# Row norm, convolution, gating and max-shifted softmax attention over image pixels

A Trainium2 kernel in raw Bass, and a series of changes to it. Each change is traced through the code, then its result is given.

For each of two batches the kernel normalises and convolves the image, gates and projects it, and splits queries and keys into high and low fp16 parts. Attention then runs over 18 blocks of 512 queries, each against 36 pairs of 128-key groups. TensorE's `scores` fills PSUM banks 0 to 3, ScalarE's `exponentials` moves them into the 12-slot ring `E`, and `weigh` accumulates the values in banks 6 and 7, while `max_scores` and VectorE's `reduce_max` find a later block's maxima through banks 4 and 5. From pair 3 on, odd pairs have their queries' negated maxima written into PSUM by `seed` and added onto by matmuls that carry no start. Gpsimd sums one half of the exponentials, and hand-counted semaphores such as `s_ready`, `e_ready`, `adda_free` and `pv_summed` order all engines.

## The inputs

The reference program's inputs, by name, type and shape:

~~~text
x: float32 [2, 64, 96, 96]
L0_conv_n1_g: float32 [64]
L0_conv_n1_b: float32 [64]
L0_conv_w3: float32 [64, 1, 3, 3]
L0_conv_b3: float32 [64]
L0_conv_w5: float32 [64, 1, 5, 5]
L0_conv_b5: float32 [64]
L0_conv_w7: float32 [64, 1, 7, 7]
L0_conv_b7: float32 [64]
L0_conv_gate_w: float32 [64, 64]
L0_conv_gate_b: float32 [64]
L0_conv_proj_w: float32 [64, 64]
L0_conv_proj_b: float32 [64]
L0_conv_n2_g: float32 [64]
L0_conv_n2_b: float32 [64]
L0_conv_q_w: float32 [64, 64]
L0_conv_q_b: float32 [64]
L0_conv_k_w: float32 [64, 64]
L0_conv_k_b: float32 [64]
L0_conv_v_w: float32 [64, 64]
L0_conv_v_b: float32 [64]
~~~

## The kernel

This version passes the check below. Parts that the changes do not touch are left out, as marked.

~~~python
from contextlib import ExitStack
import numpy as np
import concourse.bass as bass
from concourse import mybir
F32 = mybir.dt.float32
F16 = mybir.dt.float16
ALU = mybir.AluOpType
ACT = mybir.ActivationFunctionType
AX = mybir.AxisListType
RMAX = bass.bass_isa.ReduceOp.max
B, C, H, W = 2, 64, 96, 96
P = 128
N = H * W
HR = H // 2
NHALF = HR * W
EPS = 1e-5
CH = 512
HCH = CH // 2
NCH = NHALF // CH
NBLK = N // CH
NPAIR = N // (2 * P)
NQT = CH // P
NVIS = NQT * NCH
GP = 4
NG = NPAIR // GP
NSLOT = 12
H_ACT, H_DVE = 2, 3
KW = 7
PAD = KW // 2
WINDOWS, GRP = 4, 32
WROWS = H // WINDOWS
WIN = WROWS + 2 * PAD
BIAS_ROW = WIN
XW = W + 2 * PAD
GROUPS, COLS = 4, 4
NK = C // GROUPS
NSET = NK // COLS
WN = WINDOWS * W
TAP_COLS = NK * KW
BAND_ROWS = 4
BAND_GROUPS = WROWS // BAND_ROWS
K_ROWS = KW + 1
AHEAD = 4
ROW_SUMS = 12
LASTS = NBLK - 1
DUMP_AFTER = (8, 9, 11, 12, 14, 15, 17, 18, 20, 21, 23, 25, 27, 29, 31, 33, 35, 35)
NDUMP = len(DUMP_AFTER)
DUMPS_SUMMED = 6
RECS = 8
SEEDED = (0, 1)
QK_TOP = 2.0 ** 14
ROUNDING = 1.0 + 2.0 ** -10
ONE = 2.0 ** 14
M_ROW = 1.0 / (ONE * 64)
def program(nc, x, x_rows, conv_w, per_row, per_channel, matrices, matrices_t, out):
    with ExitStack() as ctx:
        def sb(name, shape, dt=F32):
            return ctx.enter_context(nc.sbuf_tensor(name, shape, dt))
        def sem(name):
            return ctx.enter_context(nc.semaphore(name))
        def flat(t):
            return t.rearrange("p a b -> p (a b)")
        f_dram = nc.dram_tensor("f_scratch", (B, C, N), F32, kind="Internal").ap()
# ... lines 64 to 73 left out
        WG, WP, WV, WQ, WK = range(5)
# ... lines 75 to 79 left out
        N_XR, N_BANDS = B * NK * WINDOWS * XW, TAP_COLS * WROWS
        N_E, N_Q = NSLOT * 2 * CH, NHALF
# ... lines 82 to 84 left out
        E = arena[:, 0:N_E].rearrange("p (t s c) -> p t s c", s=NSLOT, t=2)
        QQ = arena[:, N_E:N_E + N_Q].bitcast(F16).rearrange("p (h n) -> p h n", h=2)
        KK = arena[:, N_E + N_Q:N_E + 2 * N_Q].bitcast(F16).rearrange("p (h n) -> p h n", h=2)
# ... lines 88 to 90 left out
        N_QS = 2 * 3 * CH // 2
        QS = arena2[:, 0:N_QS].bitcast(F16).rearrange("p (s k c) -> p s k c", s=2, k=3)
        accA = arena2[:, N_QS:N_QS + 2 * CH].rearrange("p (s c) -> p s c", s=2)
        accB = arena2[:, N_QS + 2 * CH:N_QS + 3 * CH]
        N_SHIFT, N_W = WROWS * GRP, GROUPS * TAP_COLS
# ... lines 96 to 113 left out
        QM = sb("QM", [P, 2, CH], F16)
# ... lines 115 to 127 left out
        V = vals[:].rearrange("p (t h c) -> p t h c", h=2, c=C)
        T = E[:, 0, 0:4, :]
        gs = E[:, 1, 0:4, :]
        QH, QL, KH, KL = QQ[:, 0, :], QQ[:, 1, :], KK[:, 0, :], KK[:, 1, :]
        ps = ctx.enter_context(nc.psum_tensor("ps", [P, 8, CH], F32))
        S_BANK, MX_BANK, ACC_BANK = 0, 4, 6
        SUM_BANK = MX_BANK
        GS_PAIRS = 4
        STAT_BANK = 3
        STAT1_BANK = (7, 3)
        PROJ_BANK = 2
# ... lines 139 to 214 left out
        QK_CHUNKS = [(0, 0)] + [(1, c) for c in range(NCH)] + [(0, c) for c in range(1, NCH)]
        ITEMS = QK_CHUNKS + [(2, g) for g in range(NCH)]
        LOOK = 3
        LATE = 2
        ITEM_BANK = (2, 3, 6)
        FIRST_MX = (0, 4)
        def looks_after(i):
            each = len(ITEMS) - LOOK - LATE
            return range(min(max(0, i - LOOK), each) * NVIS // each, min(max(0, i + 1 - LOOK), each) * NVIS // each)
        BESIDE = 2 * NSET - 2
        def conv_bank(s):
            return 4 if s >= BESIDE else 4 * (s % 2)
        def blk(b, j):
            return NBLK * b + j
        def slot_of(par, p):
            return (NPAIR * par + p) % NSLOT
        def is_seeded(b, p):
            return b in SEEDED and p % 2 == 1 and p >= 3
        SEEDS = sum(is_seeded(SEEDED[0], p) for p in range(NPAIR))
        def seeds_before(b, j, p):
            return SEEDS * (NBLK * SEEDED.index(b) + j) + sum(is_seeded(b, q) for q in range(p))
        def pair0(b, j):
            return NPAIR * blk(b, j)
        def dumps_before(b, j, g):
            return 16 * (NDUMP // 2 * (LASTS * b + j) + g // 2)
        block = ctx.enter_context(nc.Block())
        @block.sync
        def _(sp):
            def load_x(b):
                for h in (0, 1):
                    sp.dma_start(xs[C * h:C * h + C, :], x[b, :, h * NHALF:(h + 1) * NHALF]).then_inc(x_ready, 16)
            def load_rows(b):
                for q in range(NSET):
                    at = slice(COLS * q, COLS * q + COLS)
                    sp.dma_start(xr[:, b, at, :, :], x_rows[b, :, at, :, :]).then_inc(xr_in[b][q], 16)
            def put_convolved(b, q):
                s = NSET * b + q
                sp.wait_ge(conv_out, s + 1)
                for h in range(COLS):
                    sp.dma_start(f_dram[b].rearrange("(h g q) (r n) -> q h r g n", h=COLS, g=GROUPS, r=WROWS)[q, h],
                                 evac[GRP * h:GRP * h + WROWS, s % 2, :, :]).then_inc(f_out[s % 2], 16)
            def written(s):
                sp.wait_ge(f_out[s % 2], 16 * COLS * (s // 2 + 1))
            def get_convolved(b, q):
                for half in (0, 1):
                    sp.dma_start(f[C * half + q:C * half + C:NSET, :], f_dram[b, q:C:NSET, half * NHALF:(half + 1) * NHALF]
                                 ).then_inc(f_in, 16)
# ... lines 262 to 283 left out
            for q in range(NSET - 1):
                put_convolved(1, q)
            def stage_queries(at, half):
                for part, of in ((0, QH), (1, QL)):
                    for h in (0, 1):
                        sp.dma_start(QS[C * h:C * h + C, half, part, :], of[C * half:C * half + C, bass.ds(at, CH)]
                                     ).then_inc(qs_in[half], 16)
            def stage_max_queries(at, half):
                for h in (0, 1):
                    sp.dma_start(QM[C * h:C * h + C, half, :], QH[C * half:C * half + C, bass.ds(at, CH)]
                                 ).then_inc(qm_in[half], 16)
            def first_queries(b):
                sp.wait_ge(hi_ready, 2 * NCH * b + 1)
# ... lines 297 to 301 left out
                stage_queries(0, 0)
            def pixels(at, half, h):
                return bass.ds(at + half * NHALF + h * HCH, HCH)
            def attend(b, i, par, store, queries=True, max_queries=True):
                n = blk(b, 2 * i + par)
                here, after, before = i * CH, (i + 1) * CH, (i - 1) * CH
                if not isinstance(i, int):
                    here, after, before = sp.snap(here), sp.snap(after), sp.snap(before)
                if queries:
                    if not (b == 0 and par == 0 and isinstance(i, int) and i == 0):
                        sp.wait_ge(s_ready, NPAIR * n)
                    stage_queries(after if par else here, 1 - par)
                if max_queries:
                    sp.wait_ge(mx_ready, NVIS * (n + 1))
                    stage_max_queries(after, par)
                if not (b == 0 and isinstance(i, int) and i == 0):
                    sp.wait_ge(o_ready, n)
                for h in (1, 0):
                    sp.dma_start(xst[C * h:C * h + C, par, :], x1[C * par:C * par + C, bass.ds(here + h * HCH, HCH)]
                                 ).then_inc(xst_ready[par], 16)
                if store:
                    store_out(b, i - 1, before, par)
            def store_out(b, i, at, par):
                sp.wait_ge(o_ready, blk(b, 2 * i + par) + 2)
                for h in (0, 1):
                    sp.dma_start(out[b, :, pixels(at, par, h)], ot[C * h:C * h + C, par, :]
                                 ).then_inc(o_stored[par], 16)
# ... lines 329 to 349 left out
            for par in (0, 1):
                sp.wait_ge(o_stored[par], 32 * (B * NBLK // 2 + 1))
        @block.gpsimd
        def _(pool):
            band = shifts[0:K_ROWS, :, :]
            nc.gpsimd.memset(band, 0.0).then_inc(pool_step, 1)
            nc.gpsimd.memset(ident[:], 0.0).then_inc(pool_step, 1)
            nc.gpsimd.memset(ones[:], 1.0).then_inc(const_ready, 1)
            nc.gpsimd.memset(flat(wT[:]), 0.0).then_inc(const_ready, 1)
            nc.gpsimd.memset(flat(wnat), 0.0).then_inc(const_ready, 1)
            pool.wait_ge(pool_step, 2)
            nc.gpsimd.affine_select(out=band, in_=band, compare_op=ALU.not_equal, fill=1.0, base=0,
                                    pattern=[[-1, WROWS], [1, GRP]], channel_multiplier=-1).then_inc(pool_step, 1)
            pool.wait_ge(pool_step, 3)
            nc.gpsimd.affine_select(out=band, in_=band, compare_op=ALU.is_ge, fill=0.0, base=KW - 1,
                                    pattern=[[0, WROWS], [0, GRP]], channel_multiplier=-1).then_inc(pool_step, 1)
            pool.wait_ge(pool_step, 4)
            last = shifts[0:K_ROWS, :, BIAS_ROW]
            nc.gpsimd.affine_select(out=last, in_=last, compare_op=ALU.not_equal, fill=1.0, base=-KW,
                                    pattern=[[0, WROWS]], channel_multiplier=1).then_inc(shifts_ready, 1)
            pool.wait_ge(shifts_ready, 1)
            nc.gpsimd.affine_select(out=ident[:], in_=ident[:], compare_op=ALU.not_equal, fill=1.0, base=0,
                                    pattern=[[-1, P]], channel_multiplier=1).then_inc(const_ready, 1)
            nc.gpsimd.memset(one16[:], ONE).then_inc(const_ready, 1)
            nc.gpsimd.sem_inc(adda_free, NSLOT)
            pool.wait_ge(wstat_ready, 1)
            nc.gpsimd.partition_all_reduce(wmax[:], wstat[:], P, RMAX).then_inc(wmax_ready, 1)
            pool.wait_ge(core_ready, 1)
            for k in range(NSET):
                for e, w in enumerate((0, WINDOWS - 1)):
                    pool.wait_ge(rows_scaled, NK + COLS * (k + 1))
                    at = xr[:, 1, COLS * k:COLS * k + COLS, w, PAD:PAD + W]
                    nc.gpsimd.tensor_tensor(at, at, edges[:, e:e + 1].unsqueeze(2).to_broadcast([P, COLS, W]), ALU.mult
                                            ).then_inc(xr_ready, 1)
            def add_a(n, p):
                e = E[:, 0, slot_of(n % 2, p), :]
                pool.wait_ge(e_ready, NPAIR * n + p + 2)
                pool.wait_ge(adda_free, NSLOT + NPAIR * n + p)
                nc.gpsimd.tensor_tensor(accA[:, n % 2, :], accA[:, n % 2, :], e, ALU.add).then_inc(adda_free, 1)
            def first_a(n):
                pool.wait_ge(e_ready, NPAIR * n + 3)
                nc.gpsimd.tensor_tensor(accA[:, n % 2, :], E[:, 0, slot_of(n % 2, 0), :], E[:, 0, slot_of(n % 2, 1), :],
                                        ALU.add).then_inc(adda_free, 2)
            def dump(b, j, g):
                n, k = blk(b, j), g % 2
                at = slot_of(n % 2, 2 * g)
                pool.wait_ge(e_ready, NPAIR * n + 2 * g + 3)
                if g >= 2:
                    pool.wait_ge(dumped[k], dumps_before(b, j, g))
                    pool.dma_start(accD[:, k, :], E[:, 1, at:at + 2, :].rearrange("p s c -> p (s c)"), accum_op=ALU.add
                                   ).then_inc(dumped[k], 16)
                else:
                    if n:
                        pool.wait_ge(accb_out, n)
                    pool.dma_start(accD[:, k, :], E[:, 1, at:at + 2, :].rearrange("p s c -> p (s c)")).then_inc(dumped[k], 16)
            def total(n):
                pool.wait_ge(adda_free, NSLOT + NPAIR * (n + 1))
                pool.wait_ge(accb_out, n + 1)
                if n:
                    pool.wait_ge(rs_ready, n)
                nc.gpsimd.tensor_tensor(accS[:], accA[:, n % 2, :], accB[:], ALU.add).then_inc(sum_ready, 1)
            def fill_source(n):
                pool.wait_ge(m_ready, n + 1)
                nc.gpsimd.tensor_scalar(mseed[:, n % 2, :], QS[:, n % 2, 2, :], ONE * C, None, ALU.mult).then_inc(mseed_ready, 1)
            def attend(b, j):
                n = blk(b, j)
                fill_source(n)
                first_a(n)
                for p in range(2, NPAIR):
                    add_a(n, p)
                    if j < LASTS:
                        for g in range(NDUMP):
                            if DUMP_AFTER[g] == p:
                                dump(b, j, g)
                    if j and p == DUMPS_SUMMED + 2:
                        total(n - 1)
                    if j and p == 33:
                        pool.wait_ge(rec_ready, RECS * n)
                        pool.wait_ge(pv_summed, 2 * n)
                        nc.gpsimd.tensor_tensor(pvt[:], pvt[:], rec[:], ALU.mult).then_inc(norm_done, 1)
            for b in range(B):
                for c in range(NCH):
                    pool.wait_ge(sig_ready, NCH * b + c + 1)
                    at = f[:, c * CH:(c + 1) * CH]
                    nc.gpsimd.tensor_tensor(at, at, gs[:, c % 3, :], ALU.mult).then_inc(fg_ready, 1)
                pool.wait_ge(spread_ready, b + 1)
                nc.gpsimd.partition_all_reduce(reach[:], spread[:], P, RMAX).then_inc(reach_ready, 1)
                for c, (which, chunk) in enumerate(QK_CHUNKS):
                    n = 2 * NCH * b + c
                    cols = slice(chunk * CH, (chunk + 1) * CH)
                    hi, lo = ((QH, QL), (KH, KL))[which]
                    pool.wait_ge(t_ready, n + 1)
                    pool.wait_ge(hi_ready, n + 1)
                    nc.gpsimd.tensor_tensor(lo[:, cols], T[:, c % 4, :], hi[:, cols], ALU.subtract).then_inc(lo_ready, 1)
                for j in range(NBLK):
                    attend(b, j)
                if b + 1 < B:
                    total(blk(b, NBLK - 1))
        @block.scalar
        def _(act):
            act.sem_inc(e_ready, 1)
            def exponentials(n, p):
                m = NPAIR * n + p
                buf = p % 2
                act.wait_ge(s_ready, m + 1)
                act.wait_ge(pv_free, m + 1)
                act.wait_ge(adda_free, m + 1)
                if m >= NSLOT:
                    was, q = divmod(m - NSLOT, NPAIR)
                    b, j = divmod(was, NBLK)
                    if j < LASTS:
                        act.wait_ge(dumped[q // 2 % 2], dumps_before(b, j, q // 2) + 16)
                    else:
                        act.wait_ge(addb_free, NPAIR * b + q + 1)
                nc.scalar.activation(E[:, :, slot_of(n % 2, p), :],
                                     ps[:, S_BANK + 2 * buf:S_BANK + 2 * buf + 2, :],
                                     ACT.Exp, scale=bnd[:, 6:7]).then_inc(e_ready, 1)
            def move_pv(n):
                act.wait_ge(pv_free, NSLOT + NPAIR * (n + 1))
                if n:
                    act.wait_ge(pv_summed, 2 * n)
                nc.scalar.activation(flat(pvc[:]), ps[:, ACC_BANK, :], ACT.Copy).then_inc(acc_copied, 1)
            def turn_pv(n):
                act.wait_ge(acc_free, n + 1)
                for h in (0, 1):
                    nc.scalar.activation(pvx[C * h:C * h + C, :], pvc[C - C * h:2 * C - C * h, h, :], ACT.Copy).then_inc(pv_turned, 1)
            def copy_row_sums(n, bank):
                act.wait_ge(rs_ready, n + 1)
                if n:
                    act.wait_ge(rec_ready, RECS * n)
                nc.scalar.activation(rsum[:], ps[:, bank, 0:HCH], ACT.Copy).then_inc(rs_copied, 1)
            def widen_maxima(n):
                act.wait_ge(m4_done, n + 1)
                if n:
                    act.wait_ge(mb_ready, n)
                nc.scalar.activation(negm[:], m4[:].unsqueeze(2).to_broadcast([P, NQT, P]), ACT.Copy, scale=-M_ROW
                                     ).then_inc(nm_ready, 1)
            def place_maxima(n):
                act.wait_ge(mb_ready, n + 1)
                nc.scalar.activation(QS[:, n % 2, 2, :], ps[:, S_BANK, :], ACT.Copy).then_inc(m_ready, 1)
            def seed(b, j, p):
                n = blk(b, j)
                act.wait_ge(mseed_ready, n + 1)
                act.wait_ge(e_ready, NPAIR * n + p)
                nc.scalar.activation(ps[:, S_BANK + 2:S_BANK + 4, :], mseed[:, n % 2, :].unsqueeze(1).to_broadcast([P, 2, CH]), ACT.Copy
                                     ).then_inc(seeded, 1)
            def attend(b, j):
                n = blk(b, j)
                for p in range(NPAIR):
                    exponentials(n, p)
                    if p == ROW_SUMS + 3 and j:
                        copy_row_sums(n - 1, S_BANK)
                    if p + 2 < NPAIR and is_seeded(b, p + 2):
                        seed(b, j, p + 2)
                    if p == 1 and j:
                        move_pv(n - 1)
                    if p == 4 and j:
                        turn_pv(n - 1)
                    if p == NPAIR - 3 and j + 1 < NBLK:
                        widen_maxima(n + 1)
                    if p == NPAIR - 1 and j + 1 < NBLK:
                        place_maxima(n + 1)
            def root(n):
                act.wait_ge(var_ready, n + 1)
                nc.scalar.activation(var[:, 1:2], var[:, 0:1], ACT.Sqrt).then_inc(root_ready, 1)
            def scale_rows(b, k):
                at = xr[:, b, k, :, PAD:PAD + W]
                nc.scalar.activation(at, at, ACT.Identity, bias=aff1[:, b, 1, k:k + 1], scale=aff1[:, b, 0, k:k + 1]
                                     ).then_inc(rows_scaled, 1)
            def take_bands(i):
                act.wait_ge(bands_ps, i + 1)
                nc.scalar.activation(bands[:, :, BAND_ROWS * i:BAND_ROWS * i + BAND_ROWS].rearrange("p m r -> p r m"),
                                     ps[:, i, 0:BAND_ROWS * TAP_COLS].rearrange("p (r m) -> p r m", r=BAND_ROWS), ACT.Copy
                                     ).then_inc(bands_out, 1)
# ... lines 524 to 530 left out
            for b in range(B):
# ... lines 532 to 559 left out
                for i, (which, chunk) in enumerate(ITEMS):
# ... lines 561 to 563 left out
                    if which == 2:
                        act.wait_ge(v_ps, NCH * b + chunk + 1)
                        nc.scalar.activation(vals[:, chunk * CH:(chunk + 1) * CH], ps[:, bank, :], ACT.Copy).then_inc(v_out, 1)
                    else:
                        n = 2 * NCH * b + i
# ... lines 569 to 583 left out
        def _(dve):
            steps = [0]
            def chain(ins):
                steps[0] += 1
                ins.then_inc(dve_step, 1)
                dve.wait_ge(dve_step, steps[0])
            dve.sem_inc(o_ready, 1)
            dve.sem_inc(mx_free, 1)
            def row_masks():
# ... lines 593 to 596 left out
                chain(nc.vector.tensor_scalar(edges[:, 0:2], edges[:, 0:2], -1.0, 1.0, ALU.mult, ALU.add))
                nc.vector.tensor_scalar(core[:], ones[:], edges[:, 2:3], None, ALU.mult).then_inc(core_ready, 1)
            def joint_kernel():
                dve.wait_ge(cw_in, 16)
                r = slice(0, K_ROWS)
                chain(nc.vector.tensor_tensor(wsum[r, :], wraw[r, 0, :], wraw[r, 1, :], ALU.add))
                nc.vector.tensor_tensor(wsum[r, :], wsum[r, :], wraw[r, 2, :], ALU.add).then_inc(wsum_ready, 1)
            def weight_norms():
                dve.wait_ge(nat_in, 32)
# ... lines 606 to 613 left out
                last.then_inc(wstat_ready, 1)
            def moments(n, share, gamma=None):
                bank = STAT1_BANK[n] if n < B else STAT_BANK
                dve.wait_ge(st_ps, 2 * n + 1)
# ... lines 618 to 623 left out
                chain(nc.vector.scalar_tensor_tensor(out=tot[:, 1:2], in0=ps[:, bank, 2:3], scalar=share,
                                                     in1=tot[:, 1:2], op0=ALU.mult, op1=ALU.add))
                nc.vector.tensor_scalar(var[:, 0:1], tot[:, 1:2], EPS, None, ALU.add).then_inc(var_ready, 1)
                dve.wait_ge(root_ready, n + 1)
                chain(nc.vector.reciprocal(tot[:, 1:2], var[:, 1:2]))
# ... lines 629 to 636 left out
            def norm(n, gamma, beta):
                moments(n, 1.0 / P, gamma)
                nc.vector.scalar_tensor_tensor(out=aff[:, 1:2], in0=aff[:, 0:1], scalar=tot[:, 0:1], in1=prm[:, beta:beta + 1],
                                               op0=ALU.mult, op1=ALU.add).then_inc(aff_ready, 1)
            def row_stats(b):
                for k in range(NK):
# ... lines 643 to 647 left out
            def row_norm(b):
                dve.wait_ge(rowp_in, 16)
                moments(b, 1.0 / H)
                chain(nc.vector.tensor_scalar(aff1[:, b, 0, :], rowp[:, 0, :], tot[:, 1:2], None, ALU.mult))
                nc.vector.scalar_tensor_tensor(out=aff1[:, b, 1, :], in0=aff1[:, b, 0, :], scalar=tot[:, 0:1],
                                               in1=rowp[:, 1, :], op0=ALU.mult, op1=ALU.add).then_inc(aff_ready, 1)
            def mask_rows(k):
                dve.wait_ge(rows_scaled, COLS * (k + 1))
                for e, w in enumerate((0, WINDOWS - 1)):
                    at = xr[:, 0, COLS * k:COLS * k + COLS, w, PAD:PAD + W]
                    nc.vector.tensor_scalar(at, at, edges[:, e:e + 1], None, ALU.mult).then_inc(xr_ready, 1)
            def take_convolved(s):
                dve.wait_ge(conv_ps, s + 1)
                if s >= 2:
                    dve.wait_ge(f_out[s % 2], 16 * COLS * (s // 2))
                nc.vector.tensor_copy(evac[:, s % 2, :, :], ps[:, conv_bank(s):conv_bank(s) + 4, 0:WN]).then_inc(conv_out, 1)
            def reduce_max(m, v, bank=MX_BANK):
                if v == 0 and m:
                    dve.wait_ge(m4_done, m // NVIS)
                dve.wait_ge(mx_ready, m + 1)
                nc.vector.reduce_max(flat(mxp[:])[:, v:v + 1], flat(ps[:, bank:bank + 2, :]), AX.X).then_inc(mx_free, 1)
            def maxima(n):
                dve.wait_ge(mx_free, 1 + NVIS * (n + 1))
                if n:
                    dve.wait_ge(nm_ready, n)
                nc.vector.reduce_max(m4[:], mxp[:], AX.X).then_inc(m4_done, 1)
            def add_b(b, n, p):
                e = E[:, 1, slot_of(n % 2, p), :]
                dve.wait_ge(e_ready, NPAIR * n + p + 2)
                if p == 1:
                    nc.vector.tensor_tensor(ps[:, SUM_BANK, :], E[:, 1, slot_of(n % 2, 0), :], e, ALU.add).then_inc(addb_free, 2)
                else:
                    dve.wait_ge(addb_free, NPAIR * b + p)
                    nc.vector.tensor_tensor(ps[:, SUM_BANK, :], ps[:, SUM_BANK, :], e, ALU.add).then_inc(addb_free, 1)
            def sum_dumps(b, j):
                n = blk(b, j)
                for k in (0, 1):
                    dve.wait_ge(dumped[k], dumps_before(b, j + 1, 0))
                chain(nc.vector.tensor_tensor(accD[:, 0, :], accD[:, 0, :], accD[:, 1, :], ALU.add))
                if n:
                    dve.wait_ge(sum_ready, n)
                nc.vector.tensor_tensor(accB[:], accD[:, 0, 0:CH], accD[:, 0, CH:2 * CH], ALU.add).then_inc(accb_out, 1)
            def sums_out(b, n):
                dve.wait_ge(addb_free, NPAIR * (b + 1))
# ... lines 692 to 701 left out
            def add_pv(n):
                dve.wait_ge(acc_copied, n + 1)
                nc.vector.tensor_tensor(flat(pvc[:]), ps[:, ACC_BANK + 1, :], flat(pvc[:]), ALU.add).then_inc(acc_free, 1)
            def sum_pv(n):
                dve.wait_ge(pv_turned, 2 * (n + 1))
                dve.wait_ge(o_ready, n + 1)
                for h in (0, 1):
                    at = slice(C * h, C * h + C)
                    nc.vector.tensor_tensor(pvt[at, :], pvc[at, h, :], pvx[at, :], ALU.add).then_inc(pv_summed, 1)
            def normalize(n):
                dve.wait_ge(rec_ready, RECS * (n + 1))
                dve.wait_ge(pv_summed, 2 * (n + 1))
                nc.vector.tensor_tensor(pvt[:], pvt[:], rec[:], ALU.mult).then_inc(norm_done, 1)
            def write_out(b, j):
                n = blk(b, j)
                done = (b * (NBLK // 2) + j // 2) * 32
                dve.wait_ge(norm_done, n + 1)
                dve.wait_ge(xst_ready[j % 2], done + 32)
                dve.wait_ge(o_stored[j % 2], done + 32)
                nc.vector.scalar_tensor_tensor(out=ot[:, j % 2, :], in0=pvt[:], scalar=prm[:, VB:VB + 1],
                                               in1=xst[:, j % 2, :], op0=ALU.add, op1=ALU.add).then_inc(o_ready, 1)
            def attend(b, j):
                n = blk(b, j)
                if j:
                    add_pv(n - 1)
                for p in range(NPAIR):
                    if p < NPAIR - AHEAD:
                        if j + 1 < NBLK:
                            if j:
                                reduce_max(NVIS * (n + 1) + AHEAD + p, AHEAD + p)
                            else:
                                v = p + p // 8
                                reduce_max(NVIS * (n + 1) + v, v)
                    elif j + 2 < NBLK:
                        v = p - (NPAIR - AHEAD)
                        reduce_max(NVIS * (n + 2) + v, v)
                    if j == LASTS and p + 1 < NPAIR:
                        add_b(b, n, p + 1)
                    if j and p == 10:
                        sum_pv(n - 1)
                    if j and p == DUMPS_SUMMED:
                        sum_dumps(b, j - 1)
                    if j == 0 and p < NPAIR - AHEAD and p % 8 == 7:
                        reduce_max(NVIS * (n + 1) + p + p // 8 + 1, p + p // 8 + 1)
                    if p == NPAIR - AHEAD - 1 and j + 1 < NBLK:
                        maxima(n + 1)
                    if j:
                        if ROW_SUMS + 5 <= p < ROW_SUMS + 5 + 2 * RECS and p % 2:
                            reciprocals(n - 1, (p - ROW_SUMS - 5) // 2)
                        if p == 35:
                            write_out(b, j - 1)
                if j == LASTS:
                    sums_out(b, n)
            joint_kernel()
            dve.wait_ge(const_ready, 4)
            row_masks()
            row_stats(0)
            row_norm(0)
            for k in range(NSET):
                mask_rows(k)
            row_stats(1)
            take_convolved(0)
            row_norm(1)
            nc.vector.tensor_copy(ident16[:], ident[:]).then_inc(const_ready, 1)
# ... lines 766 to 768 left out
            for b in range(B):
                def x1_stats(c):
                    dve.wait_ge(x1_ready, NCH * b + c + 1)
                    at = x1[:, c * CH:(c + 1) * CH]
                    nc.vector.bn_stats(bn[:, c, :], at).then_inc(bn_done, 1)
                for c in range(NCH):
# ... lines 775 to 779 left out
                    nc.vector.scalar_tensor_tensor(out=at, in0=ps[:, PROJ_BANK + c % 2, :], scalar=prm[:, PB:PB + 1],
                                                   in1=xs[:, c * CH:(c + 1) * CH], op0=ALU.add,
                                                   op1=ALU.add).then_inc(x1_ready, 1)
                    if c:
                        x1_stats(c - 1)
# ... lines 785 to 800 left out
                def normalize_x1(first, last):
                    at = slice(first * CH, last * CH)
                    nc.vector.tensor_scalar(f[:, at], x1[:, at], aff[:, 0:1], aff[:, 1:2], ALU.mult, ALU.add).then_inc(h_dve, 1)
                dve.wait_ge(aff_ready, B + b + 1)
                normalize_x1(H_ACT, H_ACT + H_DVE)
                dve.wait_ge(reach_ready, b + 1)
                dve.wait_ge(wmax_ready, 1)
                chain(nc.vector.scalar_tensor_tensor(out=bnd[:, 0:1], in0=reach[:, 0:1], scalar=mean_abs[:], in1=reach[:, 1:2],
                                                     op0=ALU.add, op1=ALU.add))
                chain(nc.vector.scalar_tensor_tensor(out=bnd[:, 0:1], in0=bnd[:, 0:1], scalar=tot[:, 1:2], in1=wmax[:, 4:5],
                                                     op0=ALU.mult, op1=ALU.mult))
                chain(nc.vector.tensor_tensor(bnd[:, 1:2], bnd[:, 0:1], wmax[:, 5:6], ALU.add))
                chain(nc.vector.scalar_tensor_tensor(out=bnd[:, 2:4], in0=wmax[:, 0:2], scalar=bnd[:, 1:2],
                                                     in1=wmax[:, 2:4], op0=ALU.mult, op1=ALU.add))
                chain(nc.vector.tensor_scalar(bnd[:, 2:4], bnd[:, 2:4], 1e-12, ROUNDING / QK_TOP, ALU.max, ALU.mult))
                chain(nc.vector.reciprocal(bnd[:, 4:6], bnd[:, 2:4]))
                nc.vector.tensor_tensor(bnd[:, 7:9], bnd[:, 4:6], prm[:, QB:QB + 2], ALU.mult).then_inc(scale_ready, 1)
                chain(nc.vector.tensor_tensor(bnd[:, 6:7], bnd[:, 2:3], bnd[:, 3:4], ALU.mult))
                chain(nc.vector.tensor_scalar(bnd[:, 6:7], bnd[:, 6:7], C ** -0.5, None, ALU.mult))
                if b == 0:
                    take_convolved(BESIDE + 1)
                normalize_x1(H_ACT + H_DVE, NCH)
                for c in range(NVIS):
                    kc, qt = divmod(c, NQT)
                    reduce_max(NVIS * blk(b, 0) + c, NCH * qt + kc, FIRST_MX[c % 2])
                maxima(blk(b, 0))
                for j in range(NBLK):
                    attend(b, j)
            n = blk(B - 1, NBLK - 1)
            add_pv(n)
            sum_pv(n)
            dve.wait_ge(rs_ready, n + 1)
            dve.wait_ge(norm_done, n)
            nc.vector.reciprocal(rec[:], ps[:, MX_BANK + 1, 0:HCH]).then_inc(rec_ready, RECS)
            normalize(n)
            write_out(B - 1, NBLK - 1)
        @block.tensor
        def _(pe):
            pe.sem_inc(pv_free, NSLOT)
            def stats(n, of, bank=STAT_BANK, between=None):
                pe.wait_ge(st_in, n + 1)
                nc.tensor.matmul(ps[:, bank, 0:2], of[:], mv[:], start=True, stop=True).then_inc(st_ps, 1)
                if between is not None:
                    between()
                pe.wait_ge(st_in, n + 2)
                nc.tensor.matmul(ps[:, bank, 2:3], of[:], dev[:, 1:2], start=True, stop=True).then_inc(st_ps, 1)
            def scores(par, p, peers, seeds=None):
                if peers is not None:
                    pe.wait_ge(e_ready, peers + 1)
                keys = slice(p * P, (p + 1) * P)
                terms = ((KH[:, keys], 0), (KL[:, keys], 0), (KH[:, keys], 1), (one16[:], 2))
                if seeds is not None:
                    pe.wait_ge(seeded, seeds)
                    terms = terms[:3]
                for k, (of, part) in enumerate(terms):
                    for t in (0, 1):
                        rows = slice(C * t, C * t + C)
                        a = nc.tensor.matmul(ps[:, S_BANK + 2 * (p % 2) + t, :], of[rows], QS[rows, par, part, :],
                                             start=(k == 0 and seeds is None), stop=(k == len(terms) - 1),
                                             skip_group_check=True)
                a.then_inc(s_ready, 1)
            def weigh(par, p, n):
                pe.wait_ge(e_ready, n + 2)
                for t in (0, 1):
                    for r in (0, 1):
                        rows = slice(C * r, C * r + C)
                        a = nc.tensor.matmul(ps[C * t:C * t + C, ACC_BANK + r, :], V[rows, p, t, :],
                                             E[rows, t, slot_of(par, p), :], start=(p == 0), stop=(p == NPAIR - 1),
                                             skip_group_check=True)
                a.then_inc(pv_free, 1)
            def max_scores(half, qt, kc, m, bank=MX_BANK):
                for t in (0, 1):
                    rows = slice(C * t, C * t + C)
                    a = nc.tensor.matmul(ps[:, bank + t, :], QM[rows, half, qt * P:(qt + 1) * P],
                                         KH[rows, kc * CH:(kc + 1) * CH], start=True, stop=True)
                a.then_inc(mx_ready, 1)
            def spread_maxima(n):
                pe.wait_ge(nm_ready, n + 1)
                for q in range(NQT):
                    for h in (0, 1):
                        a = nc.tensor.matmul(ps[C * h:C * h + C, S_BANK, q * P:(q + 1) * P], negm[:, q, 0:C], ident16[:],
                                             start=True, stop=True)
                a.then_inc(mb_ready, 1)
            def row_sums_of_parts(n, bank):
                pe.wait_ge(accb_out, n + 1)
                for h in (0, 1):
                    nc.tensor.matmul(ps[C * h:C * h + C, bank, 0:HCH], ones[:, 0:C],
                                     accB[:, h * HCH:(h + 1) * HCH], start=True, stop=False)
                pe.wait_ge(adda_free, NSLOT + NPAIR * (n + 1))
                for h in (0, 1):
                    a = nc.tensor.matmul(ps[C * h:C * h + C, bank, 0:HCH], ones[:, 0:C],
                                         accA[:, n % 2, h * HCH:(h + 1) * HCH], start=False, stop=True)
                a.then_inc(rs_ready, 1)
            def row_sums(n, bank):
                pe.wait_ge(sum_ready, n + 1)
                for h in (0, 1):
                    a = nc.tensor.matmul(ps[C * h:C * h + C, bank, 0:HCH], ones[:, 0:C],
                                         accS[:, h * HCH:(h + 1) * HCH], start=True, stop=True)
                a.then_inc(rs_ready, 1)
            def attend(b, i, par, first=False, looks=2):
                j = 2 * i + par
                n = blk(b, j)
                n0 = pair0(b, j)
                staged = (b * NCH + i + par + 1) * 64
                max_staged = (b * NCH + i + par + 1) * 32
                ahead_staged = (b * NCH + i + 2) * 32
                def visit(p):
                    if p < NPAIR - AHEAD:
                        if looks:
                            v = p + (p // 8 if first else AHEAD)
                            pe.wait_ge(mx_free, NVIS * (n + 1) + v + 1)
                            max_scores(1 - par, v // NCH, v % NCH, NVIS * (n + 1) + v)
                    elif looks == 2:
                        v = p - (NPAIR - AHEAD)
                        pe.wait_ge(mx_free, NVIS * (n + 2) + v + 1)
                        max_scores(par, v // NCH, v % NCH, NVIS * (n + 2) + v)
                for p in range(0, NPAIR, 2):
                    if p == 0 and looks:
                        pe.wait_ge(qm_in[1 - par], max_staged)
                    if p == NPAIR - AHEAD and looks == 2:
                        pe.wait_ge(qm_in[par], ahead_staged)
                    visit(p)
                    if p + 2 < NPAIR:
                        if p == ROW_SUMS + 2 and not first:
                            pe.wait_ge(rs_copied, n)
                        scores(par, p + 2, n0 + p + 1)
                        scores(par, p + 3, n0 + p + 2, seeds_before(b, j, p + 4) if is_seeded(b, p + 3) else None)
                    elif looks:
                        pe.wait_ge(m_ready, n + 2)
                        pe.wait_ge(qs_in[1 - par], staged)
                        scores(1 - par, 0, n0 + p + 1)
                        scores(1 - par, 1, n0 + p + 2)
                    visit(p + 1)
                    if p == 0 and not first:
                        pe.wait_ge(acc_free, n)
                    weigh(par, p, n0 + p)
                    if p == ROW_SUMS and not first:
                        pe.wait_ge(e_ready, n0 + p + 4)
                        row_sums(n - 1, S_BANK)
                    if p == NPAIR - 4 and looks:
                        pe.wait_ge(e_ready, n0 + p + 4)
                        spread_maxima(n + 1)
                    if first and looks and p < NPAIR - AHEAD and p % 8 == 6:
                        v = p + 1 + p // 8 + 1
                        pe.wait_ge(mx_free, NVIS * (n + 1) + v + 1)
                        max_scores(1 - par, v // NCH, v % NCH, NVIS * (n + 1) + v)
                    weigh(par, p + 1, n0 + p + 1)
# ... lines 948 to 962 left out
            def convolve(b, q, taps=range(KW)):
                s = NSET * b + q
                if 0 in taps:
                    pe.wait_ge(xr_ready, 2 * (s + 1))
                    if s >= 2:
                        pe.wait_ge(conv_out, s if s > BESIDE else s - 1)
                for dx in taps:
                    for g in range(GROUPS):
# ... lines 971 to 991 left out
            for b in range(B):
                if b:
                    pe.wait_ge(e_ready, pair0(b, 0) + 1)
                def gate(c):
                    n = NCH * b + c
                    if c >= 2:
                        pe.wait_ge(sig_ready, n - 1)
                    nc.tensor.matmul(ps[:, c % 2, :], wT[:, WG, :], f[:, c * CH:(c + 1) * CH], start=True,
                                     stop=True).then_inc(gate_ready, 1)
                pe.wait_ge(f_in, 16 * 2 * NSET * (b + 1))
                gate(0)
# ... lines 1003 to 1005 left out
                for c in range(NCH):
# ... lines 1007 to 1012 left out
                    nc.tensor.matmul(ps[:, PROJ_BANK + c % 2, :], wT[:, WP, :], f[:, c * CH:(c + 1) * CH], start=True,
                                     stop=True).then_inc(proj_ready, 1)
                    if b == 0 and c < KW:
                        convolve(1, NSET - 2, (c,))
# ... lines 1017 to 1071 left out
def kernel(**inputs):
# ... lines 1073 to 1077 left out
    columns = [np.tile(raw[n], 2)[:, None] for n in both]
    def by_slot(a, axis):
        shape = a.shape[:axis] + (COLS, GROUPS, NSET) + a.shape[axis + 1:]
        return np.moveaxis(a.reshape(shape), (axis + 1, axis + 2, axis), (axis, axis + 1, axis + 2)).reshape(
            a.shape[:axis] + (GROUPS, NK) + a.shape[axis + 1:])
# ... lines 1083 to 1104 left out
    for name, a in given.items():
        arrays[f"in_{name}"] = a = np.ascontiguousarray(a)
        args.append(nc.dram_tensor(f"in_{name}", a.shape, mybir.dt.from_np(a.dtype), kind="ExternalInput").ap())
    out = nc.dram_tensor("out", (B, C, N), F32, kind="ExternalOutput").ap()
# ... lines 1109 to 1112 left out
~~~

## The check

Each version is built for the chip and then run in the instruction-level simulator with its race detector on. The run must end, and the outputs must be finite and agree with the reference within bounds. A version can fail by a data race (a PSUM bank conflict among them), a semaphore race, a deadlock, NaN or inf, wrong values, a read of memory that it has not written, or a refusal by the build. The simulator fills memory that was never written with NaN and refuses most reads of bytes that still belong to an earlier tile.

## Change 1, to the kernel above

~~~diff
--- before.py
+++ after.py
@@ -855,9 +855,11 @@
                 for k, (of, part) in enumerate(terms):
                     for t in (0, 1):
                         rows = slice(C * t, C * t + C)
-                        a = nc.tensor.matmul(ps[:, S_BANK + 2 * (p % 2) + t, :], of[rows], QS[rows, par, part, :],
-                                             start=(k == 0 and seeds is None), stop=(k == len(terms) - 1),
-                                             skip_group_check=True)
+                        for h in (0, 1):
+                            cols = slice(C * h, C * h + C)
+                            a = nc.tensor.matmul(ps[cols, S_BANK + 2 * (p % 2) + t, :], of[rows, cols], QS[rows, par, part, :],
+                                                 start=(k == 0 and seeds is None), stop=(k == len(terms) - 1),
+                                                 skip_group_check=True)
                 a.then_inc(s_ready, 1)
             def weigh(par, p, n):
                 pe.wait_ge(e_ready, n + 2)
@@ -871,8 +873,9 @@
             def max_scores(half, qt, kc, m, bank=MX_BANK):
                 for t in (0, 1):
                     rows = slice(C * t, C * t + C)
-                    a = nc.tensor.matmul(ps[:, bank + t, :], QM[rows, half, qt * P:(qt + 1) * P],
-                                         KH[rows, kc * CH:(kc + 1) * CH], start=True, stop=True)
+                    for h in (0, 1):
+                        a = nc.tensor.matmul(ps[C * h:C * h + C, bank + t, :], QM[rows, half, qt * P + C * h:qt * P + C * h + C],
+                                             KH[rows, kc * CH:(kc + 1) * CH], start=True, stop=True)
                 a.then_inc(mx_ready, 1)
             def spread_maxima(n):
                 pe.wait_ge(nm_ready, n + 1)
~~~

The change splits each matmul in `scores` and `max_scores` into two, each taking 64 stationary columns and writing 64 output partitions of the same bank. Two things are to be checked: whether every `start=False` matmul in `scores`, the seeded pairs included, finds the written-bits of its own 64 partitions set, and whether the single increment of `s_ready` or `mx_ready` covers all the split matmuls before it.

`start=(k == 0 and seeds is None)` holds for both values of `h`, so an unseeded pair starts each 64-partition half of its two banks itself. The Trainium skill's page "PSUM — Partial Sum Buffer" says that a start clears written-bits only on the bank and 32-partition quadrants it writes. `h = 0` touches quadrants 0 and 1, `h = 1` quadrants 2 and 3, each over all 512 columns. Neither start disturbs the other half, and the later terms add.

Seeded pairs are odd with `p >= 3` and use banks 2 and 3. Pair 1 is unseeded and leaves every bit there set. In the loop of `attend`, `weigh` uses banks 6 and 7, `max_scores` 4 and 5, `row_sums` and `spread_maxima` 0, and ScalarE's seed changes no bits. All three seeded terms add.

`a` ends as the last of 16 matmuls in `scores` (12 when seeded) and of 4 in `max_scores`. Matmuls complete in program order, so its increment covers the rest, and each call still increments once.

Verdict: it passes the check.

Result: the version passed the check.

## Change 2, to the kernel above

This one passes the check and is taken as given; a later change starts from it.

~~~diff
--- before.py
+++ after.py
@@ -411,6 +411,13 @@
             def fill_source(n):
                 pool.wait_ge(m_ready, n + 1)
                 nc.gpsimd.tensor_scalar(mseed[:, n % 2, :], QS[:, n % 2, 2, :], ONE * C, None, ALU.mult).then_inc(mseed_ready, 1)
+            def fold_pv(n):
+                pool.wait_ge(pv_turned, 2 * (n + 1))
+                if n:
+                    pool.wait_ge(o_ready, n + 1)
+                for h in (0, 1):
+                    at = slice(C * h, C * h + C)
+                    nc.gpsimd.tensor_tensor(pvt[at, :], pvc[at, h, :], pvx[at, :], ALU.add).then_inc(pv_summed, 1)
             def attend(b, j):
                 n = blk(b, j)
                 fill_source(n)
~~~

## Change 3, on top of change 2

~~~diff
--- before.py
+++ after.py
@@ -430,6 +430,8 @@
                                 dump(b, j, g)
                     if j and p == DUMPS_SUMMED + 2:
                         total(n - 1)
+                    if j and p == 12:
+                        fold_pv(n - 1)
                     if j and p == 33:
                         pool.wait_ge(rec_ready, RECS * n)
                         pool.wait_ge(pv_summed, 2 * n)
@@ -450,8 +452,11 @@
                     nc.gpsimd.tensor_tensor(lo[:, cols], T[:, c % 4, :], hi[:, cols], ALU.subtract).then_inc(lo_ready, 1)
                 for j in range(NBLK):
                     attend(b, j)
+                n = blk(b, NBLK - 1)
                 if b + 1 < B:
-                    total(blk(b, NBLK - 1))
+                    total(n)
+                else:
+                    fold_pv(n)
         @block.scalar
         def _(act):
             act.sem_inc(e_ready, 1)
@@ -744,8 +749,6 @@
                         reduce_max(NVIS * (n + 2) + v, v)
                     if j == LASTS and p + 1 < NPAIR:
                         add_b(b, n, p + 1)
-                    if j and p == 10:
-                        sum_pv(n - 1)
                     if j and p == DUMPS_SUMMED:
                         sum_dumps(b, j - 1)
                     if j == 0 and p < NPAIR - AHEAD and p % 8 == 7:
@@ -835,7 +838,6 @@
                     attend(b, j)
             n = blk(B - 1, NBLK - 1)
             add_pv(n)
-            sum_pv(n)
             dve.wait_ge(rs_ready, n + 1)
             dve.wait_ge(norm_done, n)
             nc.vector.reciprocal(rec[:], ps[:, MX_BANK + 1, 0:HCH]).then_inc(rec_ready, RECS)
~~~

The change moves the addition of `pvc` and `pvx` into `pvt` from the printed `sum_pv` calls on the vector engine to `fold_pv` calls on gpsimd. Two things are to be checked: whether `fold_pv`'s waits on `pv_turned` and `o_ready` can be met where gpsimd now reaches them, and whether `pv_summed` gets two increments for every block, each batch's last included, before `pvt` and `pvc` are reused.

Block 1 is the first with `j` nonzero. Gpsimd reaches `fold_pv(0)` after `add_a(1, 12)`, which needs 13 exponentials of the block; ScalarE issues `turn_pv(0)` after the fifth, so `pv_turned` reaches 2. With `n` equal to 0 there is no `o_ready` wait.

The fold raises `pv_summed` by 2, which is what the wait at `p == 33` asks. The counts close here, before any batch's end.

What decides is the queue order `add_a(1, 12)`, `dump`, `fold_pv(0)`. `add_a` spans 128 partitions, so core 4 reads 64 to 79. The `h = 1` addition spans 64 partitions from 64, which the race detector deals out 16 per core from the first of them, so core 0 reads 64 to 79. The Trainium skill's page "GPSIMD Engine Reference" says that a core starts the next instruction once its own share is done. `add_a(1, 12)` waits for `adda_free` at 60 and makes it 61. Neither `pv_turned >= 2` nor the dump's waits on `e_ready` and `dumped` require 61. Core 0 can read `pvc` while core 4 still reads `accA` on the same partitions, and the race detector refuses two cores reading the same 16 partitions at once: a race.

Verdict: it fails with a data race.

Result: the version failed with a data race.

~~~text
RaceCondition: Serialization hazard (Pool instruction with Q7 core 4 reading SBUF partitions 64-79 then Pool instruction with Q7 core 0 reading SBUF partitions 64-79): the earlier instruction is Pool instruction #127 and engine Pool is only synchronized with Pool instructions through #125 when the current instruction issues; two Q7 cores both reading, or both writing, the same 16 SBUF partitions at the same time can corrupt data and hang the Pool engine (seen on trn2 hardware). Make the Pool engine wait for the earlier instruction's completion before it issues the current one.
Earlier instruction:
I-844 :  PL TensorTensor wait:S[adda_free]>=60 out=[dt.float32@arena2_set+2048:[[3072, 128], [1, 512]]] in=[dt.float32@arena2_set+2048:[[3072, 128], [1, 512]], dt.float32@arena_set:[[26112, 128], [1, 512]]] op=AluOpType.add  update:S[adda_free]++1
[cut]
~~~

## Change 4, to the kernel above

~~~diff
--- before.py
+++ after.py
@@ -871,8 +871,9 @@
             def max_scores(half, qt, kc, m, bank=MX_BANK):
                 for t in (0, 1):
                     rows = slice(C * t, C * t + C)
-                    a = nc.tensor.matmul(ps[:, bank + t, :], QM[rows, half, qt * P:(qt + 1) * P],
-                                         KH[rows, kc * CH:(kc + 1) * CH], start=True, stop=True)
+                    for h in (0, 1):
+                        a = nc.tensor.matmul(ps[C * h:C * h + C, bank + t, :], QM[rows, half, qt * P + C * h:qt * P + C * h + C],
+                                             KH[rows, kc * CH:(kc + 1) * CH], start=True, stop=True)
                 a.then_inc(mx_ready, 1)
             def spread_maxima(n):
                 pe.wait_ge(nm_ready, n + 1)
~~~

The change splits each matmul in `max_scores` into two, each taking 64 columns of `QM` and writing 64 partitions of the same bank, and leaves `scores` as it was. Two things are to be checked: whether the one increment of `mx_ready` implies that all four matmuls have landed before `reduce_max` reads both banks, and whether each query's scores stay on the partition that `mxp` and `spread_maxima` assume.

Each call issues four matmuls: `t` picks the bank, `bank + t`, and `h` picks partitions 0 to 63 or 64 to 127. `a.then_inc(mx_ready, 1)` sits on the last, `t = 1` and `h = 1`. The Trainium skill's page "TensorE: Matmul & The Clock Gate" says that matmuls start and complete in program order, so its increment means that all four have landed. `reduce_max` waits for `mx_ready` at `m + 1` before it reads both banks. In the other direction `visit` waits for `mx_free` at `m + 1`; that counter starts at 1, so `m` reductions have finished before the banks are overwritten.

Half `h` takes stationary columns `qt * P + C * h` onward and writes partitions `C * h` onward, so query `qt * P + i` lands on partition `i` for all 128. `reduce_max` stores column `v`, with `qt` equal to `v // NCH`, and `maxima` folds nine columns into each of four. `spread_maxima` multiplies `negm[:, q, 0:C]` by `ident16` into columns `q * P` onward, which returns partition `i` to query `q * P + i`.

Verdict: it passes the check.

Result: the version passed the check.
